# A change to a kernel

A Trainium2 kernel in Tile for eight cores. Each change is traced through the code before it is run; then its result is given, and at the end why.

## The inputs

From the reference program:

~~~python
kernel_name = 'mk_sandwich_d1_jaxref_r8_f4ca7e'
~~~

The reference program's inputs, by name, type and shape, before any split over the cores:

~~~text
L0_attn_x: bfloat16 [8, 512, 128]
L0_attn_w_q: bfloat16 [16, 64, 128]
L0_attn_w_k: bfloat16 [16, 64, 128]
L0_attn_w_v: bfloat16 [16, 64, 128]
L0_attn_w_o: bfloat16 [1024, 128]
L0_ffn_wqkv: bfloat16 [2, 128, 1536]
L0_ffn_q_scale: bfloat16 [2, 64]
L0_ffn_k_scale: bfloat16 [2, 64]
L0_ffn_wo: bfloat16 [2, 512, 128]
L0_ffn_ln_g: bfloat16 [2, 128]
L0_ffn_ln_b: bfloat16 [2, 128]
L0_ffn_w1: bfloat16 [2, 128, 682]
L0_ffn_b1: bfloat16 [2, 682]
L0_ffn_w2: bfloat16 [2, 341, 128]
L0_ffn_b2: bfloat16 [2, 128]
~~~

## The kernel

This version passes the check below.

~~~python
import math
import numpy as np
import ml_dtypes
import concourse.bass as bass
from concourse import mybir
BF = mybir.dt.bfloat16
F32 = mybir.dt.float32
AF = mybir.ActivationFunctionType
OP = mybir.AluOpType
AX = mybir.AxisListType
T = 512
HID = 341
SET_E = "natural_log_exp_and_others"
SET_G = "gelu_and_others"
def input_shard_spec():
    return {"L0_attn_x": (("core_a", "core_b", "hbm"), None, None)}
def _const_mats():
    eye = np.eye(128, dtype=np.float64)
    cen = eye - 1.0 / 128
    cl = cen.copy()
    cl[64:] = 0
    cu = cen.copy()
    cu[:64] = 0
    ones = np.full((128, 128), 1.0 / 128)
    brow = np.zeros((128, 128))
    brow[0] = 1
    brow[32] = 1
    blk = np.zeros((128, 2))
    blk[:64, 0] = 1
    blk[64:, 1] = 1
    key = np.arange(128)[:, None]
    q = np.arange(64)[None, :]
    ok = (key - q >= 0) & (key - q <= 64)
    m = np.where(ok, 0.0, -1e30)
    m_first = np.where(ok & (key >= 64), 0.0, -1e30)
    std = np.concatenate([m, m] * 4, axis=1)
    first = np.concatenate([m_first, m] * 4, axis=1)
    el = eye.copy()
    el[64:] = 0
    eu = eye.copy()
    eu[:64] = 0
    caus = np.where(np.arange(128)[None, :] >= np.arange(128)[:, None], 0.0, -1e30)
    a = np.concatenate([eye, cen, ones, blk, caus, caus], axis=1)
    b = np.concatenate([cl, cu, brow, std, first, el, eu], axis=1)
    return a.astype(ml_dtypes.bfloat16), b.astype(ml_dtypes.bfloat16)
def _rope_tables():
    dh = 64
    half = np.arange(0, dh, 2, dtype=np.float32)
    inv = (1.0 / 10000.0 ** (half / dh)).astype(np.float32)
    t = np.arange(T, dtype=np.float32)
    fr = t[:, None] * inv[None, :]
    fr = np.concatenate([fr, fr], axis=-1).astype(np.float64)
    base = ((half + 0.4 * dh) / (1.4 * dh)).astype(np.float64)
    power = (t.astype(np.float64) - T // 2) / 32.0
    sc = base[None, :] ** power[:, None]
    sc = np.concatenate([sc, sc], axis=-1)
    sgn = np.where(np.arange(dh) < 32, -1.0, 1.0)
    a = np.stack([np.cos(fr) * sc, np.cos(fr) / sc], axis=1)
    b = np.stack([np.sin(fr) * sc * sgn, np.sin(fr) / sc * sgn], axis=1)
    a = a.reshape(4, 128, 2, 64).transpose(1, 0, 2, 3).reshape(128, 512)
    b = b.reshape(4, 128, 2, 64).transpose(1, 0, 2, 3).reshape(128, 512)
    return np.concatenate([a, b], axis=1).astype(np.float32)
def kernel(tc, ins, outs):
    nc = tc.nc
    PS = bass.MemoryType.PSUM
    x = ins["L0_attn_x"]
    out = outs[0]
    ca, cb = _const_mats()
    ca_d = nc.inline_tensor(ca, name="const_a")
    cb_d = nc.inline_tensor(cb, name="const_b")
    rope_d = nc.inline_tensor(_rope_tables(), name="const_rope")
    nosync = mybir.DependencyInfo(mybir.DependencyClass.NoSync, mybir.DependencyReason.DATA)
    with (
        tc.tile_pool(name="cst", bufs=1) as cst,
        tc.tile_pool(name="wk", bufs=4) as wk,
        tc.tile_pool(name="pp", bufs=6) as pp,
        tc.tile_pool(name="psM", bufs=8, space=PS) as psM,
    ):
        phase = {"load": None, "insts": []}
        def new_phase(table):
            ld = nc.scalar.preload_act_table_set(table)
            for i in phase["insts"]:
                tc.add_manual_dep(ld.ins, i.ins.name, nosync, reason="table order")
            phase["load"], phase["insts"] = ld, [ld]
        def act(o, i, f, **kw):
            r = nc.scalar.activation(o, i, f, **kw)
            if phase["load"] is not None:
                tc.add_manual_dep(r.ins, phase["load"].ins.name, nosync, reason="table order")
            phase["insts"].append(r)
            return r
        def M(name="psm"):
            return psM.tile([128, 512], F32, name=name, tag="M")
        xT = cst.tile([128, T], BF, name="xT")
        wT = [cst.tile([128, 1024], BF, name=f"w{i}T") for i in range(3)]
        cat = cst.tile([128, ca_d.shape[1]], BF, name="cat")
        cbt = cst.tile([128, cb_d.shape[1]], BF, name="cbt")
        rope = cst.tile([128, 2, 4, 2, 64], F32, name="rope")
        nc.scalar.dma_start(out=cat[:], in_=ca_d[:, :])
        nc.sync.dma_start_transpose(out=xT[:].unsqueeze(1), in_=x[0])
        for wt, nm in zip(wT, ("L0_attn_w_q", "L0_attn_w_k", "L0_attn_w_v")):
            nc.sync.dma_start_transpose(out=wt[:].unsqueeze(1), in_=ins[nm][:, :, :].flatten_outer_dims())
        new_phase(SET_E)
        eye = cat[:, 0:128]
        cen = cat[:, 128:256]
        ones = cat[:, 256:384]
        blk = cat[:, 384:386]
        caus = cat[:, 386:642]
        cen_l = cbt[:, 0:128]
        cen_u = cbt[:, 128:256]
        brow = cbt[:, 256:384]
        m_std = cbt[:, 384:896]
        m_first = cbt[:, 896:1408]
        eye_l = cbt[:, 1408:1536]
        eye_u = cbt[:, 1536:1664]
        wqkv = cst.tile([128, 2, 1536], BF, name="wqkv")
        qk_s = cst.tile([128, 2, 2, 64], BF, name="qk_s")
        wo1 = cst.tile([128, 8, 128], BF, name="wo1")
        wo = cst.tile([128, 2, 4, 128], BF, name="wo")
        w1 = cst.tile([128, 2, 2 * HID], BF, name="w1")
        w2 = cst.tile([128, 2, 3, 128], BF, name="w2")
        b1r = cst.tile([1, 2, 2 * HID], BF, name="b1r")
        vecs = cst.tile([128, 3, 2], BF, name="vecs")
        w1g = cst.tile([128, 2, 6, 128], BF, name="w1g")
        b1z = cst.tile([128, 2, 6, 128], BF, name="b1z")
        V1 = cst.tile([128, 4, 16, 65], BF, name="V1")
        VO = cst.tile([128, 2, 4, 8, 65], BF, name="VO")
        VE = cst.tile([128, 2, 4, 8, 65], BF, name="VE")
        QK = cst.tile([128, 2, 8, 64 + T], BF, name="QK")
        OTL = cst.tile([128, 2, 4, T], BF, name="OTL")
        UT = cst.tile([128, 2, 3, T], BF, name="UT")
        XS = [cst.tile([128, T + 1], BF, name=f"XS{i}") for i in range(4)]
        eps = cst.tile([128, 1], F32, name="eps")
        lnb = cst.tile([128, 1], F32, name="lnb")
        nc.vector.memset(eps[:], 1e-5)
        mhalf = cst.tile([128, 2], F32, name="mhalf")
        nc.vector.memset(mhalf[:], -0.5)
        nc.vector.memset(lnb[:], 0.5 * 17 * math.log(2.0))
        nc.gpsimd.memset(V1[:, :, :, 64:65], 1.0)
        nc.gpsimd.memset(w2[64:128, :, 2], 0.0)
        for t_ in XS:
            nc.gpsimd.memset(t_[:], 0.0)
        nc.vector.memset(b1z[:], 0.0)
        nc.vector.memset(w1g[:, :, 2:6:3, 85:128], 0.0)
        sp = nc.sync.dma_start
        sp(out=wo1[:], in_=ins["L0_attn_w_o"][:, :].rearrange("(k p) d -> p k d", p=128))
        sp(out=wqkv[:, 0], in_=ins["L0_ffn_wqkv"][0])
        sp(out=cbt[:], in_=cb_d[:, :])
        sp(out=rope[:].rearrange("p a b c d -> p (a b c d)"), in_=rope_d[:, :])
        for i, nm in enumerate(("L0_ffn_q_scale", "L0_ffn_k_scale")):
            sp(out=qk_s[:, :, i, :], in_=ins[nm][:, :].partition_broadcast(128))
        with nc.allow_non_contiguous_dma(reason="small vectors"):
            sp(out=wo[:], in_=ins["L0_ffn_wo"][:, :, :].rearrange("l (k p) d -> p l k d", p=128))
            for i, nm in enumerate(("L0_ffn_ln_g", "L0_ffn_ln_b", "L0_ffn_b2")):
                sp(out=vecs[:, i, :], in_=ins[nm][:, :].rearrange("l p -> p l"), allow_slow_non_contiguous=True)
            sp(out=w1[:], in_=ins["L0_ffn_w1"][:, :, :].rearrange("l c n -> c l n"))
            sp(out=b1r[:], in_=ins["L0_ffn_b1"][:, :].unsqueeze(0))
            for l in range(2):
                sp(out=w2[:, l, 0:2], in_=ins["L0_ffn_w2"][l][0:256].rearrange("(k p) d -> p k d", p=128))
            sp(out=w2[:85, :, 2], in_=ins["L0_ffn_w2"][:, 256:341].rearrange("l p d -> p l d"))
            sp(out=wqkv[:, 1], in_=ins["L0_ffn_wqkv"][1])
        def ln_rs(dps, n):
            sq = wk.tile([128, 256], BF, name="lnsq")
            nc.scalar.activation(sq[:, :n], dps, AF.Square)
            vps = M("varps")
            nc.tensor.matmul(vps[:, :n], lhsT=ones, rhs=sq[:, :n], start=True, stop=True)
            rs = wk.tile([128, 256], F32, name="lnrs")
            act(rs[:, :n], vps[:, :n], AF.Ln, bias=eps[:])
            act(rs[:, :n], rs[:, :n], AF.Exp, scale=-0.5)
            return rs
        xn = cst.tile([128, T], BF, name="xn")
        QT = cst.tile([128, 8, T], BF, name="QT")
        KT = cst.tile([128, 8, T], BF, name="KT")
        OT = cst.tile([128, 8, T], BF, name="OT")
        RL = cst.tile([128, 16 + 16, 4], F32, name="RL")
        x1 = cst.tile([128, T], BF, name="x1")
        x1n = cst.tile([128, 4, 128], BF, name="x1n")
        vecf = cst.tile([128, 3, 2], F32, name="vecf")
        wo1c = cst.tile([128, 8, 128], BF, name="wo1c")
        wsum = cst.tile([128, 8], F32, name="wsum")
        tabA = cst.tile([128, 2, 4, 2, 64], BF, name="tabA")
        tabB = cst.tile([128, 2, 4, 2, 64], BF, name="tabB")
        w2c = cst.tile([128, 3, 128], BF, name="w2c")
        w2s = cst.tile([128, 3], F32, name="w2s")
        mine = [cst.tile([128, 256 + h], BF, name=f"mine{h}") for h in range(2)]
        every = [cst.tile([128, 8, 256 + h], BF, name=f"every{h}") for h in range(2)]
        okc = cst.tile([128, 2], F32, name="okc")
        anyf = cst.tile([1, 1], F32, name="anyf")
        anyi = cst.tile([1, 1], mybir.dt.int32, name="anyi")
        st = {"proj": [0, 0], "att": [0] * 4, "step": [0] * 4, "prep": 0}
        def project(h):
            while h and st["proj"][0] < 2:
                yield
            c0 = 256 * h
            cs = slice(c0, c0 + 256)
            dps = M("xps")
            nc.tensor.matmul(dps[:, :256], lhsT=cen, rhs=xT[:, cs], start=True, stop=True)
            rs = ln_rs(dps[:, :256], 256)
            nc.vector.tensor_tensor(xn[:, cs], dps[:, :256], rs[:, :256], OP.mult)
            yield
            k = h
            for qd in range(4):
                for dst, w in ((QT, wT[0]), (KT, wT[1])):
                    ps = M("qkps")
                    p3 = ps[:].rearrange("p (a t) -> p a t", a=2)
                    for i in range(2):
                        p = 2 * qd + i
                        nc.tensor.matmul(p3[:, i, :], lhsT=w[:, p * 128:(p + 1) * 128], rhs=xn[:, cs], start=True, stop=True)
                    k += 1
                    if k % 2 == 0:
                        nc.scalar.activation(dst[:, 2 * qd:2 * qd + 2, cs], p3, AF.Copy)
                    else:
                        nc.vector.tensor_copy(dst[:, 2 * qd:2 * qd + 2, cs], p3)
                if qd % 2 == 0:
                    i = qd // 2
                    for c in (2 * h, 2 * h + 1):
                        ps = M("vps")
                        nc.tensor.matmul(ps[:], lhsT=xn[:, c * 128:(c + 1) * 128], rhs=wT[2][:, i * 512:(i + 1) * 512], start=True, stop=True)
                        src = ps[:].rearrange("p (b d) -> p b d", d=64)
                        if c % 2 == 0:
                            nc.scalar.activation(V1[:, c, 8 * i:8 * i + 8, 0:64], src, AF.Copy)
                        else:
                            nc.vector.tensor_copy(V1[:, c, 8 * i:8 * i + 8, 0:64], src)
                st["proj"][h] = qd + 1
                yield
        def norm_O(O, idx, on):
            o3 = O[:, 0:260].rearrange("p (b d) -> p b d", d=65)
            rl = RL[:, idx, :]
            nc.vector.reciprocal(rl.unsqueeze(2), o3[:, :, 64:65])
            nc.vector.tensor_tensor(
                on.rearrange("p (b d) -> p b d", d=64), o3[:, :, 0:64],
                rl.unsqueeze(2).to_broadcast([128, 4, 64]), OP.mult,
            )
        def transposed(on, n):
            tp = psM.tile([128, n, 128], BF, name="otps", tag="M")
            for i in range(n):
                nc.tensor.transpose(tp[:, i, :], on[:, i * 128:(i + 1) * 128], eye)
            return tp
        def row_max_attn(c, qd):
            nm = wk.tile([128, 4], BF, name="nm")
            n = (c + 1) * 128
            for hl in range(4):
                r0 = (hl % 2) * 64
                p = 2 * qd + hl // 2
                s = M("Sn")
                nc.tensor.matmul(s[:, 0:n], lhsT=QT[r0:r0 + 64, p, c * 128:n], rhs=KT[r0:r0 + 64, p, 0:n], start=True, stop=False, skip_group_check=True)
                nc.tensor.matmul(s[:, c * 128:n], lhsT=caus[:, 0:128], rhs=eye, start=False, stop=True, skip_group_check=True)
                mx = wk.tile([128, 1], F32, name="mx")
                nc.vector.tensor_reduce(mx[:], s[:, 0:n], AX.X, OP.max)
                nc.vector.tensor_scalar(nm[:, hl:hl + 1], mx[:], -1.0, None, OP.mult)
            return nm
        def row_max_local(l, u):
            nm = wk.tile([128, 8], BF, name="nml")
            for h in range(8):
                r0 = (h % 2) * 64
                s = M("Sn")
                nc.tensor.matmul(s[:, 0:128], lhsT=(m_first if u == 0 else m_std)[:, 0:128], rhs=eye, start=True, stop=False, skip_group_check=True)
                for w in range(2):
                    q0 = u * 128 + w * 64
                    nc.tensor.matmul(
                        s[w * 64:w * 64 + 64, 0:128],
                        lhsT=QK[r0:r0 + 64, l, h // 2, 64 + q0:128 + q0],
                        rhs=QK[r0:r0 + 64, l, 4 + h // 2, q0:q0 + 128],
                        start=False, stop=True, skip_group_check=True,
                    )
                mx = wk.tile([128, 1], F32, name="mx")
                nc.vector.tensor_reduce(mx[:], s[:, 0:128], AX.X, OP.max)
                nc.vector.tensor_scalar(nm[:, h:h + 1], mx[:], -1.0, None, OP.mult)
            return nm
        safe = False
        quads = [(c, qd) for c in range(4) for qd in range(4)]
        def attn_lane():
            while quads:
                c, qd = quads.pop(0)
                while st["proj"][0] <= qd or (c >= 2 and st["proj"][1] <= qd):
                    yield
                cs = slice(c * 128, (c + 1) * 128)
                blocks = list(range(c, -1, -1))
                groups = [blocks[i:i + 2] for i in range(0, len(blocks), 2)]
                Ps = []
                if safe:
                    nm = row_max_attn(c, qd)
                for g in groups:
                    S = [M("Se"), M("So")]
                    n = len(g)
                    if g[0] == c:
                        for par in range(2):
                            nc.tensor.matmul(S[par][:, 0:256], lhsT=eye, rhs=caus, start=True, stop=False, skip_group_check=True)
                    for bi, kb in enumerate(g):
                        for j in range(2):
                            for par in range(2):
                                r0 = par * 64
                                nc.tensor.matmul(
                                    S[par][:, (bi * 2 + j) * 128:(bi * 2 + j + 1) * 128],
                                    lhsT=KT[r0:r0 + 64, 2 * qd + j, kb * 128:(kb + 1) * 128],
                                    rhs=QT[r0:r0 + 64, 2 * qd + j, cs],
                                    start=(g[0] != c and bi == 0 and j == 0), stop=True,
                                    skip_group_check=True,
                                )
                                if safe:
                                    nc.tensor.matmul(
                                        S[par][:, (bi * 2 + j) * 128:(bi * 2 + j + 1) * 128],
                                        lhsT=nm[:, 2 * j + par:2 * j + par + 1].to_broadcast([128, 128]), rhs=eye,
                                        start=False, stop=True, skip_group_check=True,
                                    )
                    P = pp.tile([128, 2, 2, 2, 128], BF, name="P")
                    for par in range(2):
                        act(P[:, par, 0:n].rearrange("p b j q -> p (b j q)"), S[par][:, 0:n * 256], AF.Exp, scale=0.125)
                    Ps.append((g, P))
                    yield
                O = M("O")
                order = [(kb, bi, P) for g, P in Ps for bi, kb in enumerate(g)]
                order = order[1:] + order[:1]
                for ki, (kb, bi, P) in enumerate(order):
                    for j in range(2):
                        for par in range(2):
                            hl = 2 * j + par
                            nc.tensor.matmul(
                                O[:, hl * 65:hl * 65 + 65],
                                lhsT=P[:, par, bi, j, :],
                                rhs=V1[:, kb, 4 * qd + hl, :],
                                start=(ki == 0 and hl == 0), stop=(ki == len(order) - 1),
                                skip_group_check=True,
                            )
                on = wk.tile([128, 256], BF, name="on")
                norm_O(O, 4 * c + qd, on[:])
                yield
                tp = transposed(on, 2)
                nc.vector.tensor_copy(OT[:, 2 * qd:2 * qd + 2, cs], tp[:])
                st["att"][c] += 1
                yield
        def prep_tab(l):
            nc.gpsimd.tensor_tensor(tabA[:, l], rope[:, 0], qk_s[:, l].unsqueeze(1).to_broadcast([128, 4, 2, 64]), OP.mult)
            for hf in range(2):
                o = 32 * hf
                s2 = qk_s[:, l, :, 32 - o:64 - o].unsqueeze(1).to_broadcast([128, 4, 2, 32])
                nc.gpsimd.tensor_tensor(tabB[:, l, :, :, o:o + 32], rope[:, 1, :, :, o:o + 32], s2, OP.mult)
        def prep_ffn(l):
            if l == 0:
                nc.vector.tensor_copy(vecf[:], vecs[:])
            for ag in range(2):
                dst = w1g[:, l, 3 * ag:3 * ag + 3].rearrange("p a b -> p (a b)")[:, 0:HID]
                nc.gpsimd.tensor_scalar(dst, w1[:, l, ag * HID:(ag + 1) * HID], vecf[:, 0, l:l + 1], None, OP.mult)
                bps = M("b1ps")
                nc.tensor.matmul(bps[0:1, 0:HID], lhsT=vecs[:, 1, l:l + 1], rhs=w1[:, l, ag * HID:(ag + 1) * HID], start=True, stop=True)
                full = wk.tile([1, HID], F32, name="b1full", bufs=1)
                nc.vector.tensor_tensor(full[:], bps[0:1, 0:HID], b1r[:, l, ag * HID:(ag + 1) * HID], OP.add)
                bz = b1z[:, l, 3 * ag:3 * ag + 3].rearrange("p a b -> p (a b)")
                nc.vector.tensor_copy(bz[0:1, 0:HID], full[:])
                nc.vector.tensor_tensor(bz[32:33, 0:HID], full[:], bz[0:1, 0:HID], OP.subtract)
                yield
        def prep():
            while st["proj"][1] < 2:
                yield
            nc.gpsimd.memset(VO[:, :, :, :, 64:65], 1.0)
            nc.gpsimd.memset(VE[0:64, :, 0], 0.0)
            nc.gpsimd.memset(QK[:, :, :, 0:64], 0.0)
            nc.vector.tensor_reduce(wsum[:], wo1[:], AX.X, OP.add)
            nc.vector.tensor_scalar(wsum[:], wsum[:], 1.0 / 128, None, OP.mult)
            yield
            nc.gpsimd.tensor_tensor(wo1c[:], wo1[:], wsum[:].unsqueeze(2).to_broadcast([128, 8, 128]), OP.subtract)
            prep_tab(0)
            st["prep0"] = 1
            while st["att"][2] < 2:
                yield
            yield from prep_ffn(0)
            st["prep"] = 1
            yield from prep_ffn(1)
            prep_tab(1)
            st["prep"] = 2
            nc.vector.tensor_reduce(w2s[:], w2[:, 1], AX.X, OP.add)
            nc.vector.tensor_scalar(w2s[:], w2s[:], 1.0 / 128, None, OP.mult)
            yield
            nc.gpsimd.tensor_tensor(w2c[:], w2[:, 1], w2s[:].unsqueeze(2).to_broadcast([128, 3, 128]), OP.subtract)
            st["w2c"] = 1
            yield
        def x1n_lane():
            for u in range(4):
                while st["step"][u] < 4:
                    yield
                x1p = psM.tile([128, 128], BF, name="x1p", tag="M")
                h, j = divmod(u, 2)
                while st["step"][2 * h + 1] < 4:
                    yield
                nc.tensor.transpose(x1p[:], x1[:, 256 * h + j:256 * h + 256:2], eye)
                nc.vector.tensor_copy(x1n[:, u], x1p[:])
                yield
        def skew(dst, u, f):
            for hp in range(2):
                r = slice(64 * hp, 64 * hp + 64)
                f(dst[r, u * 128 + hp:u * 128 + hp + 128], r)
        def resid1(u):
            cs = slice(u * 128, (u + 1) * 128)
            n = 128
            ap = M("aps")
            for p in range(8):
                nc.tensor.matmul(ap[:, :n], lhsT=wo1c[:, p, :], rhs=OT[:, p, cs], start=(p == 0), stop=(p == 7))
            rs = ln_rs(ap[:, :n], n)
            t1 = wk.tile([128, 128], BF, name="t1")
            nc.vector.tensor_tensor(t1[:], ap[:, :n], rs[:, :n], OP.mult)
            nc.vector.tensor_tensor(x1[:, cs], t1[:], xT[:, cs], OP.add)
            yield
            dps = M("dps")
            nc.tensor.matmul(dps[:, :n], lhsT=cen, rhs=x1[:, cs], start=True, stop=True)
            rs = ln_rs(dps[:, :n], n)
            skew(XS[0], u, lambda o, r: nc.vector.tensor_tensor(o, dps[r, :n], rs[r, :n], OP.mult))
            yield
        def local_attn(l, u, X, XA):
            c0 = u * 128
            cs = slice(c0, c0 + 128)
            SQ = wk.tile([128, 8, 128], BF, name="SQ")
            for i in range(2):
                sqp = M("sqp")
                for b in range(4):
                    col = i * 512 + b * 128
                    nc.tensor.matmul(sqp[:, b * 128:(b + 1) * 128], lhsT=wqkv[:, l, col:col + 128], rhs=X[:, cs], start=True, stop=True)
                nc.scalar.activation(SQ[:, 4 * i:4 * i + 4].rearrange("p a t -> p (a t)"), sqp[:], AF.Square)
            yield
            vp = M("vp")
            nc.tensor.matmul(vp[:], lhsT=X[:, cs], rhs=wqkv[:, l, 1024:1536], start=True, stop=True)
            ssp = M("ssp")
            for b in range(8):
                nc.tensor.matmul(ssp[:, 2 * b:2 * b + 2], lhsT=SQ[:, b, :], rhs=blk, start=True, stop=True)
            rn = wk.tile([128, 16], F32, name="rn")
            nc.vector.tensor_scalar(rn[:], ssp[:, 0:16], 1e-24, None, OP.max)
            act(rn[:], rn[:], AF.Ln, scale=float(2 ** 17))
            act(rn[:], rn[:], AF.Exp, scale=-0.5, bias=lnb[:])
            nc.scalar.activation(VO[:, l, u, :, 0:64], vp[:].rearrange("p (h d) -> p h d", d=64), AF.Copy)
            nc.sync.dma_start(out=VE[64:128, l, u], in_=VO[0:64, l, u])
            if u < 3:
                nc.sync.dma_start(out=VE[0:64, l, u + 1], in_=VO[64:128, l, u])
            yield
            ms = []
            for i in range(2):
                qp = M("qp")
                nc.tensor.matmul(qp[:], lhsT=X[:, cs], rhs=wqkv[:, l, i * 512:(i + 1) * 512], start=True, stop=True)
                qn = wk.tile([128, 8, 64], BF, name="qn")
                nc.vector.tensor_tensor(qn[:], qp[:].rearrange("p (a d) -> p a d", d=64), rn[:, 8 * i:8 * i + 8].unsqueeze(2).to_broadcast([128, 8, 64]), OP.mult)
                m1 = wk.tile([128, 8, 64], BF, name="m1")
                m2 = wk.tile([128, 8, 64], BF, name="m2")
                nc.gpsimd.tensor_tensor(m1[:], qn[:], tabA[:, l, u, i].unsqueeze(1).to_broadcast([128, 8, 64]), OP.mult)
                for hf in range(2):
                    o = 32 * hf
                    nc.vector.tensor_tensor(m2[:, :, o:o + 32], qn[:, :, 32 - o:64 - o], tabB[:, l, u, i, o:o + 32].unsqueeze(1).to_broadcast([128, 8, 32]), OP.mult)
                ms.append((m1, m2))
                if i == 0:
                    yield
            yield
            for i in range(2):
                tp = M("tp")
                m1f = ms[i][0][:].rearrange("p h d -> p (h d)")
                m2f = ms[i][1][:].rearrange("p h d -> p (h d)")
                for b in range(4):
                    s = slice(b * 128, (b + 1) * 128)
                    nc.tensor.matmul(tp[:, s], lhsT=m1f[:, s], rhs=eye, start=True, stop=False)
                    nc.tensor.matmul(tp[:, s], lhsT=m2f[:, s], rhs=eye, start=False, stop=True)
                nc.scalar.activation(QK[:, l, 4 * i:4 * i + 4, 64 + c0:64 + c0 + 128], tp[:].rearrange("p (b t) -> p b t", b=4), AF.Copy)
            yield
            P = pp.tile([128, 2, 4, 2, 64], BF, name="PL", bufs=3)
            if safe:
                nm = row_max_local(l, u)
            S = [M("Se"), M("So")]
            for par in range(2):
                nc.tensor.matmul(S[par][:], lhsT=eye, rhs=(m_first if u == 0 else m_std), start=True, stop=False, skip_group_check=True)
            for j in range(4):
                for w in range(2):
                    for par in range(2):
                        r0 = par * 64
                        q0 = c0 + w * 64
                        nc.tensor.matmul(
                            S[par][:, (j * 2 + w) * 64:(j * 2 + w + 1) * 64],
                            lhsT=QK[r0:r0 + 64, l, 4 + j, q0:q0 + 128],
                            rhs=QK[r0:r0 + 64, l, j, 64 + q0:128 + q0],
                            start=False, stop=True, skip_group_check=True,
                        )
            if safe:
                for j in range(4):
                    for par in range(2):
                        nc.tensor.matmul(
                            S[par][:, j * 128:(j + 1) * 128],
                            lhsT=nm[:, 2 * j + par:2 * j + par + 1].to_broadcast([128, 128]), rhs=eye,
                            start=False, stop=True, skip_group_check=True,
                        )
            for par in range(2):
                act(P[:, par].rearrange("p j w q -> p (j w q)"), S[par][:], AF.Exp, scale=8.0)
            yield
            on = wk.tile([128, 512], BF, name="onl")
            for hh in range(2):
                O = M("OL")
                for w in (1, 0):
                    for j in range(2):
                        for par in range(2):
                            hl = 2 * j + par
                            nc.tensor.matmul(
                                O[w * 64:(w + 1) * 64, hl * 65:hl * 65 + 65],
                                lhsT=P[:, par, 2 * hh + j, w, :],
                                rhs=(VO if w else VE)[:, l, u, 4 * hh + hl, :],
                                start=(hl == 0), stop=True, skip_group_check=True,
                            )
                norm_O(O, 16 + 8 * l + 2 * u + hh, on[:, hh * 256:(hh + 1) * 256])
            yield
            t4 = transposed(on, 4)
            nc.vector.tensor_copy(OTL[:, l, :, cs], t4[:])
            yield
            yp = M("yp")
            n = 128
            nc.tensor.matmul(yp[:, :n], lhsT=eye_l, rhs=X[:, cs], start=True, stop=False)
            nc.tensor.matmul(yp[:, :n], lhsT=eye_u, rhs=X[:, c0 + 1:c0 + 129], start=False, stop=False)
            for p in range(4):
                nc.tensor.matmul(yp[:, :n], lhsT=wo[:, l, p, :], rhs=OTL[:, l, p, cs], start=False, stop=(p == 3))
            skew(XA, u, lambda o, r: nc.vector.tensor_copy(o, yp[r, :n]))
            yield
        def ffn_norm(l, u, XA, hn):
            cs = slice(u * 128, (u + 1) * 128)
            dps = M("fps")
            nc.tensor.matmul(dps[:, :128], lhsT=cen, rhs=XA[:, cs], start=True, stop=True)
            rs = ln_rs(dps[:, :128], 128)
            nc.vector.tensor_tensor(hn[:], dps[:, :128], rs[:, :128], OP.mult)
        def ffn_gate(l, u, hn):
            ps = []
            for ag in (1, 0):
                p = M("gp")
                for ci in range(3):
                    s = slice(ci * 128, (ci + 1) * 128)
                    nc.tensor.matmul(p[:, s], lhsT=b1z[:, l, 3 * ag + ci], rhs=brow, start=True, stop=False)
                    nc.tensor.matmul(p[:, s], lhsT=w1g[:, l, 3 * ag + ci], rhs=hn[:], start=False, stop=True)
                ps.append(p)
            g = wk.tile([128, 384], BF, name="g")
            act(g[:], ps[0][:, 0:384], AF.Gelu)
            nc.vector.tensor_tensor(UT[:, l, :, u * 128:(u + 1) * 128], ps[1][:, 0:384].rearrange("p (a t) -> p a t", a=3), g[:].rearrange("p (a t) -> p a t", a=3), OP.mult)
        def ffn_out(u, XA, XN):
            c0, n = u * 128, 128
            cs = slice(c0, c0 + 128)
            yp = M("y2")
            nc.tensor.matmul(yp[:, :n], lhsT=eye_l, rhs=XA[:, cs], start=True, stop=False)
            nc.tensor.matmul(yp[:, :n], lhsT=eye_u, rhs=XA[:, c0 + 1:c0 + 129], start=False, stop=False)
            for ci in range(3):
                nc.tensor.matmul(yp[:, :n], lhsT=w2[:, 0, ci, :], rhs=UT[:, 0, ci, cs], start=False, stop=(ci == 2))
            skew(XN, u, lambda o, r: nc.vector.tensor_scalar(o, yp[r, :n], vecf[r, 2, 0:1], None, OP.add))
        XB = cst.tile([128, T + 1], BF, name="XB")
        nc.gpsimd.memset(XB[:], 0.0)
        hns = {}
        def gates(pairs):
            new_phase(SET_G)
            for l, h in pairs:
                for u in (2 * h, 2 * h + 1):
                    ffn_gate(l, u, hns[l, u])
            new_phase(SET_E)
        def final(h):
            fp = M("fp")
            b0 = 256 * h
            var = wk.tile([128, 2], F32, name="fvar")
            for j in range(2):
                s = slice(j * 128, (j + 1) * 128)
                nc.tensor.matmul(fp[:, s], lhsT=XB[:, b0 + j:b0 + 256:2], rhs=cen_l, start=True, stop=False)
                nc.tensor.matmul(fp[:, s], lhsT=XB[:, b0 + 1 + j:b0 + 257:2], rhs=cen_u, start=False, stop=False)
                for ci in range(3):
                    nc.tensor.matmul(fp[:, s], lhsT=UT[:, 1, ci, b0 + j:b0 + 256:2], rhs=w2c[:, ci, :], start=False, stop=(ci == 2))
                scr = wk.tile([128, 128], BF, name="scr")
                nc.scalar.activation(scr[:], fp[:, s], AF.Square, accum_out=var[:, j:j + 1])
            act(var[:], var[:], AF.Ln, scale=1.0 / 128, bias=eps[:])
            act(var[:], var[:], AF.Exp, scale=-0.5)
            for j in range(2):
                s = slice(j * 128, (j + 1) * 128)
                nc.vector.scalar_tensor_tensor(mine[h][:, s], fp[:, s], var[:, j:j + 1], x1n[:, 2 * h + j, :], OP.mult, OP.add)
        def send(h):
            with tc.collective(replica_groups=[list(range(8))], shared_outs=[every[h][:]], sems=1) as cc:
                cc.remote_dma_broadcast_einops(every[h][:], mine[h][:], remote_sem=cc.sems[0], repeat="R p f -> S p R f")
                cc.wait_inc(cc.sems[0], 16, acquire=[every[h][:]])
            nc.sync.dma_start(out=out[:, 256 * h:256 * h + 256, :].rearrange("r (p j) d -> p r j d", j=2), in_=every[h][:, :, 0:256].rearrange("p r (j d) -> p r j d", j=2))
        def range_check(i, lo, hi):
            rl = RL[:, lo:hi].rearrange("p a b -> p (a b)")
            ok = wk.tile([128, 128], F32, name="ok", bufs=1)[:, 0:(hi - lo) * 4]
            nc.vector.tensor_scalar(ok, rl, 1e-30, None, OP.is_gt)
            nc.vector.scalar_tensor_tensor(ok, rl, 1e30, ok, OP.is_lt, OP.mult)
            nc.vector.tensor_reduce(okc[:, i:i + 1], ok, AX.X, OP.min)
        def flag_lane():
            while (1, 0) not in gated:
                yield
            range_check(0, 0, 28)
            while (1, 1) not in gated:
                yield
            range_check(1, 28, 32)
            bad = wk.tile([128, 1], BF, name="bad")
            nc.vector.tensor_tensor(okc[:, 0:1], okc[:, 0:1], okc[:, 1:2], OP.mult)
            nc.vector.tensor_scalar(bad[:], okc[:, 0:1], -1.0, 1.0, OP.mult, OP.add)
            bp = M("bp")
            nc.tensor.matmul(bp[:, 0:1], lhsT=ones, rhs=bad[:], start=True, stop=True)
            nc.vector.tensor_copy(mine[1][:, 256:257], bp[:, 0:1])
            st["flag"] = 1
        def tile_lane(u):
            while st["att"][u] < 4 or "prep0" not in st:
                yield
            yield from resid1(u)
            for l in range(2):
                X, XA = XS[2 * l], XS[2 * l + 1]
                yield from local_attn(l, u, X, XA)
                while st["prep"] < l + 1:
                    yield
                hn = wk.tile([128, 128], BF, name="hn", bufs=8)
                hns[l, u] = hn
                ffn_norm(l, u, XA, hn)
                if l == 1:
                    skew(XB, u, lambda o, r: nc.gpsimd.tensor_scalar(o, XA[r, u * 128 + r.start // 64:u * 128 + r.start // 64 + 128], vecf[r, 2, 1:2], None, OP.add))
                ready.add((l, u))
                yield
                while (l, u // 2) not in gated:
                    yield True
                if l == 0:
                    ffn_out(u, XA, XS[2])
                yield
        ready, gated = set(), set()
        def gate_lane():
            todo = [(0, 0), (0, 1), (1, 0), (1, 1)]
            while todo:
                pairs = [(l, h) for l, h in todo if {(l, 2 * h), (l, 2 * h + 1)} <= ready]
                if pairs:
                    gates(pairs)
                    gated.update(pairs)
                    todo = [p for p in todo if p not in gated]
                yield
        def out_lane():
            for h in range(2):
                while (1, h) not in gated or "w2c" not in st or (h and "flag" not in st):
                    yield
                final(h)
                yield
                send(h)
        def run(lanes):
            live = list(lanes)
            rounds = 0
            while live:
                rounds += 1
                assert rounds < 2000, st
                for g in list(live):
                    try:
                        next(g)
                    except StopIteration:
                        live.remove(g)
        def counted(u):
            g = tile_lane(u)
            while True:
                if u and st["step"][u - 1] <= st["step"][u]:
                    yield
                    continue
                before = st["att"][u]
                try:
                    r = next(g)
                except StopIteration:
                    st["step"][u] = 10 ** 6
                    return
                if before == 4 and not r:
                    st["step"][u] += 1
                yield
        run([project(0), attn_lane(), attn_lane(), attn_lane(), attn_lane(), project(1), counted(0), counted(1), counted(2), counted(3), gate_lane(), out_lane(), prep(), x1n_lane(), flag_lane()])
        nc.vector.tensor_reduce(anyf[:], every[1][0:1, :, 256:257].rearrange("p r f -> p (r f)"), AX.X, OP.max)
        nc.vector.tensor_scalar(anyi[:], anyf[:], 0.0, None, OP.is_gt)
        redo = nc.values_load(anyi[:], min_val=0, max_val=1, skip_runtime_bounds_check_because="the value is the result of is_gt")
        with tc.If(redo > 0):
            safe = True
            phase["load"], phase["insts"] = None, []
            new_phase(SET_E)
            quads.extend((c, qd) for c in range(4) for qd in range(4))
            st["att"], st["step"] = [0] * 4, [0] * 4
            ready.clear()
            gated.clear()
            run([attn_lane(), counted(0), counted(1), counted(2), counted(3), gate_lane(), x1n_lane()])
            for h in range(2):
                final(h)
            for h in range(2):
                send(h)
~~~

## The check

Each version is built for the chip and then run in the instruction-level simulator with its race detector on. The run must end, and the outputs must be finite and agree with the reference within bounds. A version can fail by a data race, a semaphore race, a deadlock, NaN or inf, wrong values, a read of memory that it has not written, or a refusal by the build. The simulator fills memory that was never written with NaN and refuses most reads of bytes that still belong to an earlier tile. Tile gives a tile its slot at its first write; tiles of one tag take their slots in the order in which the code first writes them, while other ready work may be reordered; a deadlock over slots is found when the kernel is built.

## Change 1, to the kernel above

~~~diff
--- before.py
+++ after.py
@@ -33,15 +33,15 @@
     ok = (key - q >= 0) & (key - q <= 64)
     m = np.where(ok, 0.0, -1e30)
     m_first = np.where(ok & (key >= 64), 0.0, -1e30)
-    std = np.concatenate([m, m] * 4, axis=1)
-    first = np.concatenate([m_first, m] * 4, axis=1)
-    el = eye.copy()
-    el[64:] = 0
-    eu = eye.copy()
-    eu[:64] = 0
+    std = np.concatenate([m, m], axis=1)
+    first = np.concatenate([m_first, m], axis=1)
+    e64 = np.tile(np.eye(64), (2, 8))
+    mt = np.tile(m.T, (2, 1))
+    mtf = np.tile(m_first.T, (2, 1))
     caus = np.where(np.arange(128)[None, :] >= np.arange(128)[:, None], 0.0, -1e30)
-    a = np.concatenate([eye, cen, ones, blk, caus, caus], axis=1)
-    b = np.concatenate([cl, cu, brow, std, first, el, eu], axis=1)
+    ct = [np.tile(caus[:, 64 * h:64 * h + 64].T, (2, 1)) for h in range(2)]
+    a = np.concatenate([eye, cen, ones, blk, caus, ct[0], ct[1], e64], axis=1)
+    b = np.concatenate([cl, cu, brow, std, first, mt, mtf], axis=1)
     return a.astype(ml_dtypes.bfloat16), b.astype(ml_dtypes.bfloat16)
 def _rope_tables():
     dh = 64
@@ -104,14 +104,16 @@
         cen = cat[:, 128:256]
         ones = cat[:, 256:384]
         blk = cat[:, 384:386]
-        caus = cat[:, 386:642]
+        caus = cat[:, 386:514]
+        caus_t = [cat[:, 514:642], cat[:, 642:770]]
+        e64 = cat[:, 770:1282]
         cen_l = cbt[:, 0:128]
         cen_u = cbt[:, 128:256]
         brow = cbt[:, 256:384]
-        m_std = cbt[:, 384:896]
-        m_first = cbt[:, 896:1408]
-        eye_l = cbt[:, 1408:1536]
-        eye_u = cbt[:, 1536:1664]
+        m_std = cbt[:, 384:512]
+        m_first = cbt[:, 512:640]
+        mask_t = cbt[:, 640:768]
+        mask_tf = cbt[:, 768:896]
         wqkv = cst.tile([128, 2, 1536], BF, name="wqkv")
         qk_s = cst.tile([128, 2, 2, 64], BF, name="qk_s")
         wo1 = cst.tile([128, 8, 128], BF, name="wo1")
@@ -243,7 +245,7 @@
                 p = 2 * qd + hl // 2
                 s = M("Sn")
                 nc.tensor.matmul(s[:, 0:n], lhsT=QT[r0:r0 + 64, p, c * 128:n], rhs=KT[r0:r0 + 64, p, 0:n], start=True, stop=False, skip_group_check=True)
-                nc.tensor.matmul(s[:, c * 128:n], lhsT=caus[:, 0:128], rhs=eye, start=False, stop=True, skip_group_check=True)
+                nc.tensor.matmul(s[:, c * 128:n], lhsT=caus, rhs=eye, start=False, stop=True, skip_group_check=True)
                 mx = wk.tile([128, 1], F32, name="mx")
                 nc.vector.tensor_reduce(mx[:], s[:, 0:n], AX.X, OP.max)
                 nc.vector.tensor_scalar(nm[:, hl:hl + 1], mx[:], -1.0, None, OP.mult)
@@ -253,7 +255,7 @@
             for h in range(8):
                 r0 = (h % 2) * 64
                 s = M("Sn")
-                nc.tensor.matmul(s[:, 0:128], lhsT=(m_first if u == 0 else m_std)[:, 0:128], rhs=eye, start=True, stop=False, skip_group_check=True)
+                nc.tensor.matmul(s[:, 0:128], lhsT=(m_first if u == 0 else m_std), rhs=eye, start=True, stop=False, skip_group_check=True)
                 for w in range(2):
                     q0 = u * 128 + w * 64
                     nc.tensor.matmul(
@@ -283,8 +285,14 @@
                     S = [M("Se"), M("So")]
                     n = len(g)
                     if g[0] == c:
-                        for par in range(2):
-                            nc.tensor.matmul(S[par][:, 0:256], lhsT=eye, rhs=caus, start=True, stop=False, skip_group_check=True)
+                        for hf in range(2):
+                            for par in range(2):
+                                r = slice(64 * par, 64 * par + 64)
+                                nc.tensor.matmul(
+                                    S[par][:, 0:256].rearrange("p (j h q) -> p j h q", j=2, h=2)[:, :, hf],
+                                    lhsT=caus_t[hf][r, :], rhs=e64[r, 0:128].rearrange("p (j q) -> p j q", j=2),
+                                    start=(hf == 0), stop=False, skip_group_check=True,
+                                )
                     for bi, kb in enumerate(g):
                         for j in range(2):
                             for par in range(2):
@@ -387,7 +395,8 @@
         def skew(dst, u, f):
             for hp in range(2):
                 r = slice(64 * hp, 64 * hp + 64)
-                f(dst[r, u * 128 + hp:u * 128 + hp + 128], r)
+                k = slice(u * 128 + hp, u * 128 + hp + 128)
+                f(dst[r, k], r, k)
         def resid1(u):
             cs = slice(u * 128, (u + 1) * 128)
             n = 128
@@ -402,7 +411,7 @@
             dps = M("dps")
             nc.tensor.matmul(dps[:, :n], lhsT=cen, rhs=x1[:, cs], start=True, stop=True)
             rs = ln_rs(dps[:, :n], n)
-            skew(XS[0], u, lambda o, r: nc.vector.tensor_tensor(o, dps[r, :n], rs[r, :n], OP.mult))
+            skew(XS[0], u, lambda o, r, k: nc.vector.tensor_tensor(o, dps[r, :n], rs[r, :n], OP.mult))
             yield
         def local_attn(l, u, X, XA):
             c0 = u * 128
@@ -459,8 +468,19 @@
             if safe:
                 nm = row_max_local(l, u)
             S = [M("Se"), M("So")]
-            for par in range(2):
-                nc.tensor.matmul(S[par][:], lhsT=eye, rhs=(m_first if u == 0 else m_std), start=True, stop=False, skip_group_check=True)
+            if u:
+                for par in range(2):
+                    r = slice(64 * par, 64 * par + 64)
+                    nc.tensor.matmul(S[par][:], lhsT=mask_t[r, :], rhs=e64[r, :], start=True, stop=False, skip_group_check=True)
+            else:
+                for w, mk in enumerate((mask_tf, mask_t)):
+                    for par in range(2):
+                        r = slice(64 * par, 64 * par + 64)
+                        nc.tensor.matmul(
+                            S[par][:].rearrange("p (j w q) -> p j w q", j=4, w=2)[:, :, w],
+                            lhsT=mk[r, :], rhs=e64[r, 0:256].rearrange("p (j q) -> p j q", j=4),
+                            start=(w == 0), stop=False, skip_group_check=True,
+                        )
             for j in range(4):
                 for w in range(2):
                     for par in range(2):
@@ -503,11 +523,9 @@
             yield
             yp = M("yp")
             n = 128
-            nc.tensor.matmul(yp[:, :n], lhsT=eye_l, rhs=X[:, cs], start=True, stop=False)
-            nc.tensor.matmul(yp[:, :n], lhsT=eye_u, rhs=X[:, c0 + 1:c0 + 129], start=False, stop=False)
             for p in range(4):
-                nc.tensor.matmul(yp[:, :n], lhsT=wo[:, l, p, :], rhs=OTL[:, l, p, cs], start=False, stop=(p == 3))
-            skew(XA, u, lambda o, r: nc.vector.tensor_copy(o, yp[r, :n]))
+                nc.tensor.matmul(yp[:, :n], lhsT=wo[:, l, p, :], rhs=OTL[:, l, p, cs], start=(p == 0), stop=(p == 3))
+            skew(XA, u, lambda o, r, k: nc.vector.tensor_tensor(o, yp[r, :n], X[r, k], OP.add))
             yield
         def ffn_norm(l, u, XA, hn):
             cs = slice(u * 128, (u + 1) * 128)
@@ -531,11 +549,9 @@
             c0, n = u * 128, 128
             cs = slice(c0, c0 + 128)
             yp = M("y2")
-            nc.tensor.matmul(yp[:, :n], lhsT=eye_l, rhs=XA[:, cs], start=True, stop=False)
-            nc.tensor.matmul(yp[:, :n], lhsT=eye_u, rhs=XA[:, c0 + 1:c0 + 129], start=False, stop=False)
             for ci in range(3):
-                nc.tensor.matmul(yp[:, :n], lhsT=w2[:, 0, ci, :], rhs=UT[:, 0, ci, cs], start=False, stop=(ci == 2))
-            skew(XN, u, lambda o, r: nc.vector.tensor_scalar(o, yp[r, :n], vecf[r, 2, 0:1], None, OP.add))
+                nc.tensor.matmul(yp[:, :n], lhsT=w2[:, 0, ci, :], rhs=UT[:, 0, ci, cs], start=(ci == 0), stop=(ci == 2))
+            skew(XN, u, lambda o, r, k: nc.vector.scalar_tensor_tensor(o, yp[r, :n], vecf[r, 2, 0:1], XA[r, k], OP.add, OP.add))
         XB = cst.tile([128, T + 1], BF, name="XB")
         nc.gpsimd.memset(XB[:], 0.0)
         hns = {}
@@ -574,7 +590,7 @@
             nc.vector.scalar_tensor_tensor(ok, rl, 1e30, ok, OP.is_lt, OP.mult)
             nc.vector.tensor_reduce(okc[:, i:i + 1], ok, AX.X, OP.min)
         def flag_lane():
-            while (1, 0) not in gated:
+            while (1, 0) not in gated or (0, 1) not in gated:
                 yield
             range_check(0, 0, 28)
             while (1, 1) not in gated:
@@ -600,7 +616,7 @@
                 hns[l, u] = hn
                 ffn_norm(l, u, XA, hn)
                 if l == 1:
-                    skew(XB, u, lambda o, r: nc.gpsimd.tensor_scalar(o, XA[r, u * 128 + r.start // 64:u * 128 + r.start // 64 + 128], vecf[r, 2, 1:2], None, OP.add))
+                    skew(XB, u, lambda o, r, k: nc.gpsimd.tensor_scalar(o, XA[r, k], vecf[r, 2, 1:2], None, OP.add))
                 ready.add((l, u))
                 yield
                 while (l, u // 2) not in gated:
@@ -651,7 +667,7 @@
                 if before == 4 and not r:
                     st["step"][u] += 1
                 yield
-        run([project(0), attn_lane(), attn_lane(), attn_lane(), attn_lane(), project(1), counted(0), counted(1), counted(2), counted(3), gate_lane(), out_lane(), prep(), x1n_lane(), flag_lane()])
+        run([project(0), attn_lane(), attn_lane(), attn_lane(), attn_lane(), attn_lane(), attn_lane(), project(1), counted(0), counted(1), counted(2), counted(3), gate_lane(), out_lane(), prep(), x1n_lane(), flag_lane()])
         nc.vector.tensor_reduce(anyf[:], every[1][0:1, :, 256:257].rearrange("p r f -> p (r f)"), AX.X, OP.max)
         nc.vector.tensor_scalar(anyi[:], anyf[:], 0.0, None, OP.is_gt)
         redo = nc.values_load(anyi[:], min_val=0, max_val=1, skip_runtime_bounds_check_because="the value is the result of is_gt")
~~~

### Trace

1. Hunks in order.
 - `_const_mats`: `std` and `first` narrow to 128 columns; `el`, `eu` go; `e64`, `mt`, `mtf`, `ct` arrive.
 - Slices of `cat` and `cbt` are renumbered; `eye_l`, `eye_u` vanish.
 - `row_max_attn`, `row_max_local`: drop the `[:, 0:128]` slice.
 - `attn_lane`: the causal mask becomes four K=64 matmuls into `S[par]` (tag "M").
 - `skew` passes a third argument `k`; callers in `resid1`, `local_attn`, `ffn_out` and `tile_lane` change.
 - `local_attn`: mask by K=64 matmuls; residual moves from PE to the VectorE add.
 - `ffn_out`: same, with `scalar_tensor_tensor`.
 - `flag_lane`: also waits for `(0, 1)`.
 - `run`: four `attn_lane()` become six.

2. Column offsets. `a`: eye 0, cen 128, ones 256, blk 384, caus 386, ct[0] 514, ct[1] 642, e64 770 to 1282. These equal the `cat` slices. `b`: cl 0, cu 128, brow 256, std 384, first 512, mt 640, mtf 768 to 896. These equal the `cbt` slices. `cat` grows by 640 columns and `cbt` shrinks by 768, so SBUF shrinks. Both tiles are filled by one whole DMA each. Uses of `eye_l` and `eye_u` sat only in `local_attn` and `ffn_out`, both deleted. No stale name remains.

3. Causal mask values. `caus_t[hf][r, :]` is [64, 128] with entry [q', k] = caus[k, 64·hf+q']. `e64[r, 0:128]` holds two 64-wide identities. lhsT.T @ rhs gives out[k, j, q] = caus[k, 64·hf+q], placed at column 128j+64hf+q. The old `lhsT=eye, rhs=caus` put caus[k, q] at the same columns. For par=1 the rows 64 to 127 repeat the same data through `np.tile(..., (2, 1))`. Both operands start at partition 0 or both at 64. Output [128, 2, 64] matches rhs [64, 2, 64], 128 columns in one bank.

4. Written-bits. Is a part of the bank accumulated onto stale data? hf=0 has start=True and clears the bank's bits over all four quadrants, then writes columns 0–63 and 128–191. hf=1 has start=False on columns 64–127 and 192–255: bits clear, so it overwrites. The Trainium skill's PSUM page states that a strided output sets bits only on the columns it addresses, which is exactly what hf=1 relies on. Scores with bi=0 then add on columns 0–255; bi=1 writes 256–511 with bits clear and overwrites. `start=(g[0] != c ...)` is False in a masked group, so nothing clears the mask. Closed.

5. Row tiles. The PSUM page warns that two row tiles writing one bank can collide. The mask for `S[par]` uses rows 64·par, and the scores use `r0 = par * 64`: one row tile per bank. `S[0]` and `S[1]` are separate tiles, hence separate banks. The `safe` matmuls with `nm` still use K=128 and occupy both row halves; TensorE matmuls start and complete in program order, and their lines are untouched. A reused slot is passed on only after the earlier tenant's reader. No conflict is introduced.

6. Local mask. For u≥1, out[k, (j, w, q)] = m[k, q] over 512 columns, equal to the old `[m, m] * 4`. For u=0, w=0 uses `mask_tf` and w=1 `mask_t`, matching `[m_first, m] * 4`; columns follow `(j w q)` as the scores do with `(j * 2 + w) * 64`. w=0 starts, w=1 finds clear bits and overwrites. `row_max_local` takes 128 columns of `[m, m]` or `[m_first, m]`, as before.

7. Residual adds. Old: rows 0–63 received X[:, c0..], rows 64–127 received X[:, c0+1..]. New: `k = slice(u * 128 + hp, ...)`, the same columns. For u=3, hp=1, k is 385 to 513, the width of XS. All operands start at partition 0 or at 64 together, so the quadrant hang of two SBUF inputs does not arise; `yp` is the only PSUM input. `ffn_out` computes (yp + b2) + XA. The starts move to `p == 0` and `ci == 0`, so each chain begins with a clear. Is X written? `skew(..., u, ...)` of the previous stage writes precisely X[r, k] for the same u, earlier in the same lane. Lane u+1 writes rows 64–127 from column c0+129, so there is no overlap. The XB call reads XA[r, k], identical to its old indices. Every `skew` lambda has three parameters.

8. `flag_lane`. RL rows 16+8l+2u+hh: rows 20–23 belong to l=0, u=2,3. `(0, 1) in gated` guarantees that these are traced before `range_check(0, 0, 28)`. Gating (0,1) does not depend on the flag; only the out lane for h=1 does. No cycle.

9. Six lanes: does tag "P" (bufs=6) deadlock? P tiles live across yields, and c≥2 needs two. Rounds by hand, lanes A–F:
 - r1: A(0,0) B(0,1) C(0,2) D(0,3) E(1,0) F(1,1) popped, waiting.
 - r2: A, E write P1, P2. r3: B, F write P3, P4; A, E do O. r4: C writes P5; B, F do O.
 - r5: A(1,2) P6, C does O, D P7, E(1,3) P8.
 - r6: B(2,0) P9, F(2,1) P10; A, D, E do O.
 - r7: B P11, C(2,2) P12, F P13. Held: 9–13, five.
 - r8: A(2,3) P14 takes the sixth; B's O frees 9 and 11; C P15; D(3,0) P16 makes six held: 10, 12, 13, 14, 15, 16. E(3,1) P17 has no slot in code order.

10. Follow P17. The releasing instruction is F's O over P10 and P13, coded just after E's step. F's O needs P10 and P13, both already written, and the next "M" slot after E's `Se`, `So`. E's pair holds two of eight banks while its Exp waits; earlier tiles drain since P14–P16 have slots. So F's O can be written, `norm_O` does not need P17, and P10 and P13 are freed. The PE order does not require P17's Exp before F's O. This is a wait, not a cycle.

11. Remaining rounds. r9: held 12, 14–17, so P18 fits; C's O frees 12 and 15; P19 and P20 fit. r10: A's O frees 14 and 18; P21 fits; D and E free theirs; P22 fits. r11: P23 and P24 fit. Only two-lane pairs are open at the end.

12. Other tags. `on` (bufs=4) is held over one yield: r6 peaks at A, D, E after C's `tp`, three; r10 likewise. No attention PSUM tile crosses a yield. Tile-lane tags stay paced by `counted`, with each lane a step behind: `m1` and `m2` hold at most two plus one, `PL` at most two. Quads finish long before the first `gates`; table phases keep their order through the NoSync dependencies of `new_phase` and `act`. The redo runs one attention lane with the new masks, each P pair within six.

13. Weighing. The algebra, bits, row tiles and residual columns all agree with the old values. The riskiest new access is P17's allocation under six lanes; F's O, whose inputs P10 and P13 already exist and whose "M" slot comes next, closes it. A remaining risk is slot scheduling interplay at build. Forecast: the version passes.

Verdict before the run: it passes the check (chance of passing: 88 in 100).

### Result

The version passed the check.

## Why change 1 passed

A near version read memory that it had not written, or went out of bounds:

~~~text
concourse.bass_interp.WorkerFailure: Worker process crashed during simulation: 1 (exit code 1), 2 (exit code 1), 3 (exit code 1), 4 (exit code 1), 5 (exit code 1), 6 (exit code 1), 7 (exit code 1), 8 (exit code 1)
Worker 1 raised RuntimeError: Attempt to read data for sbuf tensor RL_173 (id: 40) accessed memory that's partially uninitialized
(The other workers' errors are in this exception's `raised`, and on stderr.)
~~~

From that version to this one (the hunks that bear on the fault; 11 others are left out):

~~~diff
--- before.py
+++ after.py
@@ -575,5 +591,5 @@
             nc.vector.tensor_reduce(okc[:, i:i + 1], ok, AX.X, OP.min)
         def flag_lane():
-            while (1, 0) not in gated:
+            while (1, 0) not in gated or (0, 1) not in gated:
                 yield
             range_check(0, 0, 28)
@@ -652,5 +668,5 @@
                     st["step"][u] += 1
                 yield
-        run([project(0), attn_lane(), attn_lane(), project(1), counted(0), counted(1), counted(2), counted(3), gate_lane(), out_lane(), prep(), x1n_lane(), flag_lane()])
+        run([project(0), attn_lane(), attn_lane(), attn_lane(), attn_lane(), attn_lane(), attn_lane(), project(1), counted(0), counted(1), counted(2), counted(3), gate_lane(), out_lane(), prep(), x1n_lane(), flag_lane()])
         nc.vector.tensor_reduce(anyf[:], every[1][0:1, :, 256:257].rearrange("p r f -> p (r f)"), AX.X, OP.max)
         nc.vector.tensor_scalar(anyi[:], anyf[:], 0.0, None, OP.is_gt)
~~~

`range_check(0, 0, 28)` reads RL rows 0 to 27 in one operand, although different lanes write them. By `norm_O(O, 4 * c + qd, on[:])`, attention fills rows 0 to 15. By `16 + 8 * l + 2 * u + hh`, layer 0 fills rows 16 to 23, and layer 1 with u=0,1 fills rows 24 to 27.

`(1, 0)` in `gated` vouches for u=0,1 only. `gate_lane` gates any pair that is ready, so `(1, 0)` may be gated while u=2,3 have not yet traced their layer 0 rows 20 to 23, or even some quads of c=2,3 (among rows 8 to 15; `while st["att"][2] < 2` in `prep` makes sure of only two quads of c=2). The flag read is then traced ahead of those writes, and no dependency on them exists.

The near version has the old wait and two attention lanes, and its run stopped on `RL_173 ... partially uninitialized`. The message does not name the rows. `(1, 0)` in `gated` implies that rows 0 to 7, 16 to 19 and 24 to 27 are already traced, so the unwritten ones lie among rows 8 to 15 and 20 to 23. The earlier kernel had the same wait and passed with four lanes, so it rested on lane pace.

Now `or (0, 1) not in gated` closes this by code: (0,1) needs both u=2,3 past layer 0's attention, each of which waited for `st["att"][u] < 4` to end. Six lanes help pace; the wait removes the reliance on it. Which of the two alone would suffice was not run.

On a chip. No chip run of this version is shown, and a pass in the simulator leaves that open.

The trace in hindsight. The forecast was right. Step 8 decided it: it placed rows 20–23 with l=0, u=2,3 and saw that `(0, 1)` guarantees their writes. It did not go on to rows 8 to 15, which the same wait covers through `att`, nor say that the old wait left them open. Step 13 ranked P17's slot as the riskiest access; the near run, with the old wait, failed on the RL read instead.

The P counts recount correctly: five held after r7, six when P17 is asked for. The pass settles the doubt over P17 and the build. "Quads finish long before the first `gates`" in step 12 was not counted there. One sentence of step 12 is false: that each lane is a step behind and that `m1` and `m2` hold at most two plus one. `counted` only keeps a lane from getting ahead of the lane before it. By step 9's rounds `att[0]` and `att[1]` both reach 4 in r7, so lanes 0 and 1 take each step in the same round and four `m1` and four `m2` are held before the first `tp`. That is exactly `bufs=4`, so the slots still suffice, with none to spare.

To carry over. When the number or order of lanes changes in a traced schedule, list every row a summary read covers and check that its wait condition implies each writer has been traced, not only the writers of the last-named pair.
